# A change to a kernel

A Trainium2 kernel in Tile for eight cores. Each change is traced through the code before it is run; then its result is given, and at the end why.

## The inputs

From the reference program:

~~~python
kernel_name = 'mk_xattn_ffn_d1_seqx_r2_c2380f'
_drawn_inputs = setup_float32
def setup_float32(seed: int=0):
    np.random.seed(seed)
    _w = jnp.asarray
    def _rec_inputs():
        import jax
        import jax.numpy as jnp
        _rk = jax.random.key(0)
        x = -0.0003929 + 0.9999 * jax.random.normal(jax.random.fold_in(_rk, 1), (8, 512, 2048), jnp.float32)
        _lenS = 512 - jax.random.randint(jax.random.fold_in(_rk, 7), (8,), 0, max(1, 512 // 4) + 1, jnp.int32)
        _lenS2 = 512 - jax.random.randint(jax.random.fold_in(_rk, 8), (8,), 0, max(1, 512 // 4) + 1, jnp.int32)
        _ctx_4096P = jax.random.normal(jax.random.fold_in(_rk, 11), (8, 16, 2048), jnp.float32)
        _ctx_4096c = jax.random.dirichlet(jax.random.fold_in(_rk, 511), 0.3 * jnp.ones((16,), jnp.float32), (8, 512))
        _ctx_4096t = jnp.einsum('bsk,bkd->bsd', _ctx_4096c, _ctx_4096P)
        _ctx_4096t = _ctx_4096t * jax.lax.rsqrt(jnp.mean(jnp.square(_ctx_4096t)) + 1e-12) * 0.953939
        ctx_4096 = 2.81802e-05 + 1.00001 * (_ctx_4096t + 0.3 * jax.random.normal(jax.random.fold_in(_rk, 611), (8, 512, 2048), jnp.float32))
        return (x, ctx_4096)
    x, ctx_4096 = _rec_inputs()
    def _L0_xattn_setup():
        import jax, jax.numpy as jnp
        import numpy as np
        EMB_DIM = 256
        HEADS = 8
        key = jax.random.key(0)
        kq, kk, kv = jax.random.split(key, 3)
        B, C, N = (8, EMB_DIM, 2048)
        q = jax.random.normal(kq, (B, C, N), dtype=jnp.float32)
        k = jax.random.normal(kk, (B, C, N), dtype=jnp.float32)
        v = jax.random.normal(kv, (B, C, N), dtype=jnp.float32)
        return {'q': q, 'k': k, 'v': v}
    _L0_xattn_all = _L0_xattn_setup()
    _L0_xattn_in = {k: v for k, v in _L0_xattn_all.items() if k in ()}
    del _L0_xattn_all
    def _L0_ffn_setup():
        import jax, jax.numpy as jnp
        import numpy as np
        LORA_SCALE = 16.0 / jnp.sqrt(16.0)
        TOP_K = 2
        key = jax.random.key(0)
        k1, k2, k3, k4 = jax.random.split(key, 4)
        B_, S, D, O, E, R = (4, 1024, 2048, 2048, 4, 16)
        x = jax.random.normal(k1, (B_, S, D), dtype=jnp.float32)
        router_w = jax.random.normal(k2, (E, D), dtype=jnp.float32) * 0.02
        A = jax.random.normal(k3, (E, R, D), dtype=jnp.float32) * 0.02
        B = jax.random.normal(k4, (O,), dtype=jnp.float32)
        B = jax.random.normal(k4, (E, O, R), dtype=jnp.float32) * 0.02
        return {'x': x, 'router_w': router_w, 'A': A, 'B': B}
    _L0_ffn_all = _L0_ffn_setup()
    _L0_ffn_in = {k: v for k, v in _L0_ffn_all.items() if k in ('router_w', 'A', 'B')}
    del _L0_ffn_all
    return {'x': x, 'ctx_4096': ctx_4096, 'L0_ffn_router_w': _L0_ffn_in['router_w'], 'L0_ffn_A': _L0_ffn_in['A'], 'L0_ffn_B': _L0_ffn_in['B']}
def setup_float32(seed=0):
    import zlib
    import numpy as np
    out = dict(_drawn_inputs(seed))
    spreads = {}
    factors = {}
    for name, (base, spread) in spreads.items():
        noise = np.random.default_rng([zlib.crc32(name.encode()), seed]).standard_normal(out[name].shape)
        drawn = base * np.exp(spread * noise) if base else spread * noise
        out[name] = jnp.asarray(drawn.astype(out[name].dtype))
    for name, factor in factors.items():
        out[name] = (out[name] * factor).astype(out[name].dtype)
    return out
def setup_inputs():
    return {k: jnp.asarray(v).astype(jnp.bfloat16) for k, v in setup_float32(0).items()}
~~~

## The kernel

This version passes the check below.

~~~python
from concourse import mybir, bass
from concourse.libnrt import PhysicalAddress, get_dma_mask_from_physical, logical_to_physical_core_id
from concourse.masks import make_identity
BF = mybir.dt.bfloat16
F32 = mybir.dt.float32
OP = mybir.AluOpType
ACT = mybir.ActivationFunctionType
AX = mybir.AxisListType
P = 128
N = 2048
NB = 16
T = 4
E, R = 4, 16
ER = E * R
KW = E + ER
EPS = 1e-5
NSEM = 3
NWARM = 40
KPE = (0,)
def input_shard_spec():
    b = ("core_a", "core_b", "hbm")
    return {"x": (b, None, None), "ctx_4096": (b, None, None)}
def kernel(tc, ins, outs):
    nc = tc.nc
    xf = ins["x"].rearrange("a (t p) n -> (a t) p n", p=P)
    cf = ins["ctx_4096"].rearrange("a (t p) n -> (a t) p n", p=P)
    of = outs[0].rearrange("b (t p) n -> (b t) p n", p=P)
    V, S, G, PE = nc.vector, nc.scalar, nc.gpsimd, nc.tensor
    with (
        tc.sbuf_pool(name="const", bufs=1) as const,
        tc.sbuf_pool(name="io", bufs=1) as io,
        tc.sbuf_pool(name="work", bufs=2) as work,
        tc.sbuf_pool(name="small", bufs=3) as small,
        tc.psum_pool(name="ps_tp", bufs=2) as ps_tp,
        tc.psum_pool(name="ps_mm", bufs=3) as ps_mm,
        tc.psum_pool(name="ps_kv", bufs=1) as ps_kv,
        tc.psum_pool(name="ps_ga", bufs=1) as ps_ga,
        tc.psum_pool(name="ps_pj", bufs=1) as ps_pj,
    ):
        I32 = mybir.dt.int32
        xt = [io.tile([P, N], BF, name=f"x{t}") for t in range(T)]
        xT = [io.tile([P, NB, P], BF, name=f"xT{t}") for t in range(T)]
        cT = [io.tile([P, NB, P], BF, name=f"cT{t}") for t in range(T)]
        ct = [None] * T
        ot = xt
        recv = [[io.tile([P, N], BF, name=f"recv{r}_{t}") if r else None for t in range(T)] for r in range(8)]
        def load_x(t):
            nc.sync.dma_start(out=xt[t][:], in_=xf[t])
        def load_c(t):
            ct[t] = work.tile([P, N], BF, name="c")
            nc.sync.dma_start(out=ct[t][:], in_=cf[t])
        def load_xT(t):
            nc.sync.dma_start_transpose(out=xT[t][:], in_=xf[t])
        def load_cT(t):
            nc.sync.dma_start_transpose(out=cT[t][:], in_=cf[t])
        nc.sync.dma_start(out=xt[0][:, 0:1024], in_=xf[0][:, 0:1024])
        nc.sync.dma_start(out=xt[0][:, 1024:2048], in_=xf[0][:, 1024:2048])
        load_c(0)
        wrow = work.tile([P, N], BF, name="ekT")
        nc.sync.dma_start(out=wrow[0:E, :], in_=ins["L0_ffn_router_w"][:, :])
        nc.sync.dma_start(out=wrow[E:KW, :], in_=ins["L0_ffn_A"].rearrange("e r n -> (e r) n"))
        load_cT(0)
        load_xT(0)
        bnat = work.tile([P, E, N // P, R], BF, name="aT4", bufs=1)
        nc.sync.dma_start(out=bnat[:], in_=ins["L0_ffn_B"].rearrange("e (p j) r -> p e j r", p=P))
        load_xT(1)
        load_x(1)
        load_c(1)
        load_cT(1)
        for t in (2, 3):
            load_xT(t)
            load_cT(t)
        for t in (2, 3):
            load_x(t)
            load_c(t)
        ident = const.tile([P, P], BF, name="ident")
        make_identity(nc, ident[:])
        mhalf = const.tile([P, 1], F32, name="mhalf")
        G.memset(mhalf[:], -0.5)
        ones = const.tile([P, P], BF, name="ones")
        G.memset(ones[:], 1.0)
        mxn = [const.tile([P, P], BF, name=f"mxn{i}") for i in range(4)]
        gmp = [const.tile([P, P], BF, name=f"gm{i}") for i in range(2)]
        for m in mxn + gmp:
            G.memset(m[:], 0.0)
        sel = const.tile([P, 8, 2, 64], BF, name="sel")
        G.tensor_copy(
            out=sel[:],
            in_=ident[:, 0:16].rearrange("p (j g) -> p j g", g=2).unsqueeze(3).to_broadcast([P, 8, 2, 64]),
        )
        ones_bd = const.tile([P, P], BF, name="ones_bd")
        G.memset(ones_bd[:], 0.0)
        G.memset(ones_bd[0:64, 0:64], 1.0)
        G.memset(ones_bd[64:128, 64:128], 1.0)
        ones2 = const.tile([P, 2], BF, name="ones2")
        G.memset(ones2[:], 0.0)
        G.memset(ones2[0:64, 0:1], 1.0)
        G.memset(ones2[64:128, 1:2], 1.0)
        invn = const.tile([P, 1], BF, name="invn")
        G.memset(invn[:], 1.0 / N)
        GW = KW + 1
        wc = const.tile([P, NB, GW], BF, name="wc")
        G.memset(wc[:, :, KW:GW], 1.0 / N)
        l8 = [const.tile([P, 8], F32, name=f"l8_{i}") for i in range(2)]
        for i in range(2):
            G.memset(l8[i][:], -3.0e38)
        bT = const.tile([P, N], BF, name="bT")
        G.memset(bT[ER:P, :], 0.0)
        sumw = const.tile([P, KW], F32, name="sumw")
        bjer = const.tile([P, NB, E, R], BF, name="bjer")
        G.tensor_copy(out=bjer[:], in_=bnat[:].rearrange("p e j r -> p j e r"))
        def warmup(n):
            wu = ps_mm.tile([P, 512], F32, name="mm")
            for i in range(n):
                PE.matmul(wu[:, 0:P], lhsT=ident[:], rhs=ident[:], start=True, stop=True)
        def weights_w():
            for h in range(2):
                wp = ps_mm.tile([P, 8, P], BF, name="mm")
                for j in range(8):
                    PE.transpose(wp[:, j, 0:KW], wrow[0:KW, (h * 8 + j) * P : (h * 8 + j + 1) * P], ident[0:KW, 0:KW])
                S.copy(wc[:, h * 8 : h * 8 + 8, 0:KW], wp[:, :, 0:KW])
        def weights_b():
            sp = ps_pj.tile([P, 512], F32, name="pj")
            for j in range(NB):
                PE.matmul(sp[:, 0:KW], lhsT=ones[:], rhs=wc[:, j, 0:KW], start=(j == 0), stop=(j == NB - 1))
            S.copy(sumw[:], sp[:, 0:KW])
            bTv = bT[:].rearrange("k (p j) -> k j p", j=NB)
            for h in range(2):
                bp = ps_mm.tile([P, 8, P], BF, name="mm")
                for j in range(8):
                    PE.transpose(bp[0:ER, j, :], bjer[:, h * 8 + j].rearrange("p e r -> p (e r)"), ident[:])
                S.copy(bTv[0:ER, h * 8 : h * 8 + 8, :], bp[0:ER])
        class St:
            pass
        def moments(ga, sx, w):
            dg = small.tile([P, P], F32, name="dg", bufs=2)
            ss = small.tile([P, 1], F32, name="ss")
            V.scalar_tensor_tensor(out=dg[:], in0=ga, scalar=1.0 / N, in1=ident[:], op0=OP.mult, op1=OP.mult, accum_out=ss[:])
            nmean = small.tile([P, 1], F32, name="nmean", bufs=5)
            V.tensor_scalar(out=nmean[:], in0=sx, scalar1=-1.0, scalar2=None, op0=OP.mult)
            V.scalar_tensor_tensor(out=w, in0=sx, scalar=nmean[:], in1=ss[:], op0=OP.mult, op1=OP.add)
            V.tensor_scalar(out=w, in0=w, scalar1=0.0, scalar2=EPS, op0=OP.max, op1=OP.add)
            return nmean
        def rsqrt(w):
            y = small.tile([P, 1], F32, name="y")
            u = small.tile([P, 1], F32, name="u")
            hw = small.tile([P, 1], F32, name="hw")
            yi = y[:].bitcast(I32)
            V.tensor_scalar(out=yi, in0=w[:].bitcast(I32), scalar1=1, scalar2=None, op0=OP.logical_shift_right)
            V.tensor_scalar(out=hw[:], in0=w[:], scalar1=-0.5, scalar2=None, op0=OP.mult)
            V.tensor_scalar(out=yi, in0=yi, scalar1=-1, scalar2=0x5F3759DF, op0=OP.mult, op1=OP.add)
            for i in range(2):
                V.scalar_tensor_tensor(out=u[:], in0=y[:], scalar=y[:], in1=hw[:], op0=OP.mult, op1=OP.mult)
                V.scalar_tensor_tensor(out=y[:], in0=u[:], scalar=1.5, in1=y[:], op0=OP.add, op1=OP.mult)
            return y
        wln = const.tile([P, T], F32, name="wln")
        rln = const.tile([P, T], F32, name="rln")
        def st_bn(d):
            x = xt[d.t]
            st = small.tile([P, 4, V.BN_STATS_DIM], F32, name="st", bufs=1)
            for k in range(4):
                V.bn_stats(out=st[:, k, :], in_=x[:, k * 512 : (k + 1) * 512])
            d.mv = small.tile([P, V.BN_AGGR_DIM], F32, name="mv")
            V.bn_aggr(out=d.mv[:], in_=st[:])
            V.tensor_scalar(out=wln[:, d.t : d.t + 1], in0=d.mv[:, 1:2], scalar1=EPS, scalar2=None, op0=OP.add)
        def st_stats(d):
            t = d.t
            ga = ps_ga.tile([P, 512], F32, name="ga")
            pj = ps_pj.tile([P, 512], F32, name="pj")
            for b in range(NB):
                PE.matmul(ga[:, 0:P], lhsT=xT[t][:, b], rhs=xT[t][:, b], start=(b == 0), stop=(b == NB - 1))
                PE.matmul(pj[:, 0:1], lhsT=xT[t][:, b], rhs=invn[:], start=(b == 0), stop=(b == NB - 1))
            d.nmean = moments(ga[:, 0:P], pj[:, 0:1], wln[:, t : t + 1])
        def st_pow(lo, hi):
            G.tensor_tensor(out=rln[:, lo:hi], in0=wln[:, lo:hi], in1=mhalf[:].to_broadcast([P, hi - lo]), op=OP.pow)
        def st_q0(d):
            x = xt[d.t]
            V.tensor_scalar(out=x[:], in0=x[:], scalar1=d.mv[:, 0:1], scalar2=rln[:, d.t : d.t + 1], op0=OP.subtract, op1=OP.mult)
        def st_q(d):
            x, rstd = xt[d.t], rln[:, d.t : d.t + 1]
            nb = small.tile([P, 1], F32, name="nb")
            V.tensor_tensor(out=nb[:], in0=d.nmean[:], in1=rstd, op=OP.mult)
            for h in range(4):
                hs = slice(h * 512, (h + 1) * 512)
                S.activation(x[:, hs], x[:, hs], ACT.Identity, bias=nb[:], scale=rstd)
        def st_km1(d):
            c = ct[d.t]
            d.m1 = work.tile([P, 1024], BF, name="m1", bufs=1)
            V.tensor_tensor(out=d.m1[:, 0:1024], in0=c[:, 0:1024], in1=c[:, 1024:2048], op=OP.max)
        def st_km2(d):
            m1 = d.m1
            V.tensor_tensor(out=m1[:, 0:512], in0=m1[:, 0:512], in1=m1[:, 512:1024], op=OP.max)
            V.tensor_tensor(out=m1[:, 0:256], in0=m1[:, 0:256], in1=m1[:, 256:512], op=OP.max)
            km = small.tile([P, 1], F32, name="km")
            V.tensor_reduce(out=km[:], in_=m1[:, 0:256], axis=AX.X, op=OP.max, negate=True)
            d.dk = small.tile([P, P], BF, name="dk")
            V.tensor_scalar(out=d.dk[:], in0=ident[:], scalar1=km[:], scalar2=None, op0=OP.mult)
        def st_qmax(d, h):
            if h == 0:
                d.mT = [None, None]
            d.mT[h] = small.tile([P, P], BF, name=f"mT{h}")
            mx = mxn[(d.t % 2) * 2 + h]
            tp = ps_tp.tile([P, 8, P], BF, name="tp")
            for j in range(8):
                b = h * 8 + j
                PE.transpose(tp[:, j, :], xt[d.t][:, b * P : (b + 1) * P], ident[:])
            V.tensor_reduce(
                out=mx[:, 0:16].rearrange("p (j g) -> p j g", g=2),
                in_=tp[:].rearrange("p j (g c) -> p j g c", g=2),
                axis=AX.X, op=OP.max, negate=True,
            )
            PE.transpose(tp[:, 0, :], mx[:], ident[:])
            S.copy(d.mT[h][:], tp[:, 0, :])
        def st_ek(d):
            t = d.t
            d.kvp = kv = ps_kv.tile([P, 512], F32, name="kv")
            d.ekT = ekT = work.tile([P, NB, P], BF, name="ekT")
            if t in KPE:
                for k in range(4):
                    bs = slice(k * 4, (k + 1) * 4)
                    kp = ps_mm.tile([P, 512], F32, name="mm")
                    PE.matmul(kp[:], lhsT=ident[:], rhs=cT[t][:, bs, :], start=True, stop=False)
                    PE.matmul(kp[:], lhsT=ones[:], rhs=d.dk[:].unsqueeze(1).to_broadcast([P, 4, P]), start=False, stop=True)
                    S.activation(ekT[:, bs, :], kp[:].rearrange("p (j c) -> p j c", c=P), ACT.Exp)
            else:
                PE.matmul(kv[:, 384:512], lhsT=ones[:], rhs=d.dk[:], start=True, stop=True)
                mB = small.tile([P, P], BF, name="mB", bufs=2)
                S.copy(mB[:], kv[:, 384:512])
                for h in range(2):
                    bs = slice(h * 8, (h + 1) * 8)
                    V.tensor_tensor(
                        out=ekT[:, bs, :], in0=cT[t][:, bs, :], in1=mB[:].unsqueeze(1).to_broadcast([P, 8, P]), op=OP.add
                    )
                    S.activation(ekT[:, bs, :], ekT[:, bs, :], ACT.Exp)
        def st_kv(d):
            t, kv, ekT = d.t, d.kvp, d.ekT
            for b in range(NB):
                PE.matmul(kv[:, 0:P], lhsT=ekT[:, b, :], rhs=cT[t][:, b, :], start=(b == 0), stop=(b == NB - 1))
            for b in range(NB):
                PE.matmul(kv[:, P : P + 1], lhsT=ekT[:, b, :], rhs=ones[:, 0:1], start=(b == 0), stop=(b == NB - 1))
            kr = small.tile([P, 1], F32, name="kr")
            V.reciprocal(kr[:], kv[:, P : P + 1])
            d.kvs = small.tile([P, P], BF, name="kvs")
            V.scalar_tensor_tensor(out=d.kvs[:], in0=kv[:, 0:P], scalar=kr[:], in1=ones_bd[:], op0=OP.mult, op1=OP.mult)
        def st_sub(d):
            q = xt[d.t]
            for k in range(4):
                cs = slice(k * 512, (k + 1) * 512)
                sp = ps_mm.tile([P, 512], F32, name="mm")
                PE.matmul(sp[:], lhsT=ident[:], rhs=q[:, cs], start=True, stop=False)
                for j in range(4):
                    b = k * 4 + j
                    PE.matmul(
                        sp[:, j * P : (j + 1) * P],
                        lhsT=sel[:, b % 8].rearrange("p g c -> p (g c)"),
                        rhs=d.mT[b // 8][:], start=False, stop=(j == 3),
                    )
                S.activation(q[:, cs], sp[:], ACT.Exp)
        def st_attn(d):
            t, e = d.t, xt[d.t]
            rx = [None, None]
            aT = [None] * 4
            def sums(h):
                sc_ps = d.kvp[:, 256 + h * 16 : 272 + h * 16]
                for j in range(8):
                    b = h * 8 + j
                    PE.matmul(sc_ps[:, j * 2 : j * 2 + 2], lhsT=e[:, b * P : (b + 1) * P], rhs=ones2[:], start=True, stop=True)
                rx[h] = small.tile([P, 16], F32, name="rx")
                V.reciprocal(rx[h][:], sc_ps)
            def attn(k):
                ap = ps_mm.tile([P, 512], F32, name="mm")
                for j in range(4):
                    b = k * 4 + j
                    PE.matmul(ap[:, j * P : (j + 1) * P], lhsT=e[:, b * P : (b + 1) * P], rhs=d.kvs[:], start=True, stop=True)
                r0 = (k % 2) * 8
                aT[k] = work.tile([P, 4, P], BF, name="aT", bufs=4)
                V.tensor_tensor(
                    out=aT[k][:].rearrange("p b (g c) -> p (b g) c", g=2),
                    in0=ap[:].rearrange("p (b c) -> p b c", c=64),
                    in1=rx[k // 2][:, r0 : r0 + 8].unsqueeze(2).to_broadcast([P, 8, 64]), op=OP.mult,
                )
            def resid(k):
                bs = slice(k * 4, (k + 1) * 4)
                xp = ps_mm.tile([P, 512], F32, name="mm")
                PE.matmul(xp[:], lhsT=ident[:], rhs=aT[k][:], start=True, stop=False)
                PE.matmul(xp[:], lhsT=ident[:], rhs=xT[t][:, bs, :], start=False, stop=True)
                S.copy(xT[t][:, bs, :], xp[:].rearrange("p (j c) -> p j c", c=P))
            sums(0)
            attn(0)
            attn(1)
            sums(1)
            resid(0)
            attn(2)
            resid(1)
            attn(3)
            resid(2)
            resid(3)
        def st_gram(d):
            t = d.t
            d.ga = ps_ga.tile([P, 512], F32, name="ga")
            d.pj = ps_pj.tile([P, 512], F32, name="pj")
            for b in range(NB):
                PE.matmul(d.ga[:, 0:P], lhsT=xT[t][:, b], rhs=xT[t][:, b], start=(b == 0), stop=(b == NB - 1))
                PE.matmul(d.pj[:, 0:GW], lhsT=xT[t][:, b], rhs=wc[:, b, :], start=(b == 0), stop=(b == NB - 1))
        def st_gates1(d):
            pj = d.pj
            w = small.tile([P, 1], F32, name="w")
            nmean = moments(d.ga[:, 0:P], pj[:, KW:GW], w[:])
            l = l8[d.t % 2]
            V.scalar_tensor_tensor(out=l[:, 0:E], in0=sumw[:, 0:E], scalar=nmean[:], in1=pj[:, 0:E], op0=OP.mult, op1=OP.add)
            d.r2 = r2 = rsqrt(w)
            d.top = top = small.tile([P, 8], F32, name="top")
            V.max(out=top[:], in_=l[:])
            ntop = small.tile([P, 1], F32, name="ntop")
            V.scalar_tensor_tensor(out=ntop[:], in0=top[:, 0:1], scalar=-1.0, in1=r2[:], op0=OP.mult, op1=OP.mult)
            d.eg = small.tile([P, E], F32, name="eg")
            S.activation(d.eg[:], l[:, 0:E], ACT.Exp, bias=ntop[:], scale=r2[:])
            d.hm = small.tile([P, ER], F32, name="hm", bufs=2)
            V.scalar_tensor_tensor(out=d.hm[:], in0=sumw[:, E:KW], scalar=nmean[:], in1=pj[:, E:KW], op0=OP.mult, op1=OP.add)
        def st_gates2(d):
            l = l8[d.t % 2]
            g = small.tile([P, E], F32, name="g")
            gs = small.tile([P, 1], F32, name="gs")
            V.scalar_tensor_tensor(
                out=g[:], in0=l[:, 0:E], scalar=d.top[:, 1:2], in1=d.eg[:], op0=OP.is_ge, op1=OP.mult, accum_out=gs[:]
            )
            sc = small.tile([P, 1], F32, name="sc")
            V.reciprocal(sc[:], gs[:])
            V.scalar_tensor_tensor(out=sc[:], in0=d.r2[:], scalar=4.0, in1=sc[:], op0=OP.mult, op1=OP.mult)
            gm = gmp[d.t % 2]
            V.scalar_tensor_tensor(
                out=gm[:, 0:ER].rearrange("p (e r) -> p e r", e=E),
                in0=d.hm[:].rearrange("p (e r) -> p e r", e=E), scalar=sc[:],
                in1=g[:].unsqueeze(2).to_broadcast([P, E, R]), op0=OP.mult, op1=OP.mult,
            )
            gp = d.pj[:, 256:320].bitcast(BF)
            PE.transpose(gp, gm[:], ident[:])
            d.gT = small.tile([P, P], BF, name="gT")
            S.copy(d.gT[:], gp)
        def st_out(d):
            t = d.t
            for k in range(4):
                cs = slice(k * 512, (k + 1) * 512)
                fp = ps_tp.tile([P, 512], F32, name="tp")
                PE.matmul(fp[:], lhsT=d.gT[:], rhs=bT[:, cs], start=True, stop=False)
                for j in range(4):
                    PE.matmul(fp[:, j * P : (j + 1) * P], lhsT=xT[t][:, k * 4 + j], rhs=ident[:], start=False, stop=(j == 3))
                S.copy(ot[t][:, cs], fp[:])
        ds = []
        for t in range(T):
            d = St()
            d.t = t
            ds.append(d)
        with tc.manual_schedule(engines={mybir.EngineType.DVE}):
            warmup(NWARM)
            weights_w()
            st_bn(ds[0])
            st_pow(0, 1)
            st_km1(ds[0])
            st_q0(ds[0])
            st_km2(ds[0])
            st_qmax(ds[0], 0)
            st_qmax(ds[0], 1)
            st_ek(ds[0])
            st_sub(ds[0])
            st_km1(ds[1])
            st_km2(ds[1])
            st_kv(ds[0])
            st_stats(ds[1])
            st_pow(1, 2)
            st_attn(ds[0])
            weights_b()
            st_gram(ds[0])
            st_q(ds[1])
            for t in range(T):
                nx = ds[t + 1] if t + 1 < T else None
                if nx:
                    st_ek(nx)
                st_gates1(ds[t])
                if nx:
                    st_qmax(nx, 0)
                st_gates2(ds[t])
                if nx:
                    st_qmax(nx, 1)
                    if t + 2 < T:
                        st_km1(ds[t + 2])
                        st_km2(ds[t + 2])
                    st_kv(nx)
                    st_sub(nx)
                    if t == 0:
                        st_stats(ds[2])
                        st_stats(ds[3])
                        st_pow(2, 4)
                    if t + 2 < T:
                        st_q(ds[t + 2])
                    st_out(ds[t])
                    st_attn(nx)
                    st_gram(nx)
                else:
                    st_out(ds[t])
        shared = [recv[r][t][:] for r in range(1, 8) for t in range(T)]
        groups = [[1], [2, 3], [4, 5, 6, 7]]
        with tc.collective(replica_groups=[list(range(8))], shared_outs=shared, sems=NSEM * T) as cc:
            for arm in tc.SwitchCoreId([mybir.EngineType.Pool, mybir.EngineType.SP], n=512):
                rank = arm.logical % 8
                if rank == 0:
                    cc.wait_entry_barrier(synchronizes=shared)
                    for t in range(T):
                        nc.sync.dma_start(out=of[t], in_=ot[t][:])
                        for gi, grp in enumerate(groups):
                            n = 0
                            for r in grp:
                                src = logical_to_physical_core_id(arm.logical + r, arm.node_id_4, trn_type="TRN2")
                                n += get_dma_mask_from_physical(src, arm.pa.phys).bit_count()
                            cc.wait_inc(cc.sems[t * NSEM + gi], n, acquire=[recv[r][t][:] for r in grp])
                            for r in grp:
                                nc.sync.dma_start(out=of[r * T + t], in_=recv[r][t][:])
                else:
                    dphys = logical_to_physical_core_id(arm.logical - rank, arm.node_id_4, trn_type="TRN2")
                    dst = PhysicalAddress.from_phys(dphys)
                    mask = get_dma_mask_from_physical(arm.pa.phys, dphys)
                    gi = next(i for i, grp in enumerate(groups) if rank in grp)
                    for t in range(T):
                        cc.remote_dma(
                            recv[rank][t][:], ot[t][:], remote_sem=cc.sems[t * NSEM + gi],
                            pid=dst.pnc, routing_id=dst.rid, dma_engine_mask=mask,
                        )
~~~

## The check

Each version is built for the chip and then run in the instruction-level simulator with its race detector on. The run must end, and the outputs must be finite and agree with the reference within bounds. A version can fail by a data race, a semaphore race, a deadlock, NaN or inf, wrong values, a read of memory that it has not written, or a refusal by the build. The simulator fills memory that was never written with NaN and refuses most reads of bytes that still belong to an earlier tile. Tile gives a tile its slot at its first write; tiles of one tag take their slots in the order in which the code first writes them, while other ready work may be reordered; a deadlock over slots is found when the kernel is built.

## Change 1, to the kernel above

~~~diff
--- before.py
+++ after.py
@@ -1,4 +1,4 @@
-from concourse import mybir, bass
+from concourse import mybir
 from concourse.libnrt import PhysicalAddress, get_dma_mask_from_physical, logical_to_physical_core_id
 from concourse.masks import make_identity
 BF = mybir.dt.bfloat16
@@ -16,7 +16,6 @@
 EPS = 1e-5
 NSEM = 3
 NWARM = 40
-KPE = (0,)
 def input_shard_spec():
     b = ("core_a", "core_b", "hbm")
     return {"x": (b, None, None), "ctx_4096": (b, None, None)}
@@ -46,33 +45,27 @@
         recv = [[io.tile([P, N], BF, name=f"recv{r}_{t}") if r else None for t in range(T)] for r in range(8)]
         def load_x(t):
             nc.sync.dma_start(out=xt[t][:], in_=xf[t])
-        def load_c(t):
-            ct[t] = work.tile([P, N], BF, name="c")
-            nc.sync.dma_start(out=ct[t][:], in_=cf[t])
         def load_xT(t):
             nc.sync.dma_start_transpose(out=xT[t][:], in_=xf[t])
         def load_cT(t):
             nc.sync.dma_start_transpose(out=cT[t][:], in_=cf[t])
         nc.sync.dma_start(out=xt[0][:, 0:1024], in_=xf[0][:, 0:1024])
         nc.sync.dma_start(out=xt[0][:, 1024:2048], in_=xf[0][:, 1024:2048])
-        load_c(0)
+        load_cT(0)
         wrow = work.tile([P, N], BF, name="ekT")
         nc.sync.dma_start(out=wrow[0:E, :], in_=ins["L0_ffn_router_w"][:, :])
         nc.sync.dma_start(out=wrow[E:KW, :], in_=ins["L0_ffn_A"].rearrange("e r n -> (e r) n"))
-        load_cT(0)
+        load_xT(1)
         load_xT(0)
-        bnat = work.tile([P, E, N // P, R], BF, name="aT4", bufs=1)
+        load_x(1)
+        load_cT(1)
+        bnat = work.tile([P, E, N // P, R], BF, name="bnat", bufs=1)
         nc.sync.dma_start(out=bnat[:], in_=ins["L0_ffn_B"].rearrange("e (p j) r -> p e j r", p=P))
-        load_xT(1)
-        load_x(1)
-        load_c(1)
-        load_cT(1)
-        for t in (2, 3):
-            load_xT(t)
-            load_cT(t)
-        for t in (2, 3):
-            load_x(t)
-            load_c(t)
+        load_xT(2)
+        load_cT(2)
+        load_x(2)
+        load_xT(3)
+        load_cT(3)
         ident = const.tile([P, P], BF, name="ident")
         make_identity(nc, ident[:])
         mhalf = const.tile([P, 1], F32, name="mhalf")
@@ -141,18 +134,16 @@
             V.scalar_tensor_tensor(out=w, in0=sx, scalar=nmean[:], in1=ss[:], op0=OP.mult, op1=OP.add)
             V.tensor_scalar(out=w, in0=w, scalar1=0.0, scalar2=EPS, op0=OP.max, op1=OP.add)
             return nmean
-        def rsqrt(w):
-            y = small.tile([P, 1], F32, name="y")
+        def rsqrt(w, y):
             u = small.tile([P, 1], F32, name="u")
             hw = small.tile([P, 1], F32, name="hw")
-            yi = y[:].bitcast(I32)
-            V.tensor_scalar(out=yi, in0=w[:].bitcast(I32), scalar1=1, scalar2=None, op0=OP.logical_shift_right)
-            V.tensor_scalar(out=hw[:], in0=w[:], scalar1=-0.5, scalar2=None, op0=OP.mult)
+            yi = y.bitcast(I32)
+            V.tensor_scalar(out=yi, in0=w.bitcast(I32), scalar1=1, scalar2=None, op0=OP.logical_shift_right)
+            V.tensor_scalar(out=hw[:], in0=w, scalar1=-0.5, scalar2=None, op0=OP.mult)
             V.tensor_scalar(out=yi, in0=yi, scalar1=-1, scalar2=0x5F3759DF, op0=OP.mult, op1=OP.add)
             for i in range(2):
-                V.scalar_tensor_tensor(out=u[:], in0=y[:], scalar=y[:], in1=hw[:], op0=OP.mult, op1=OP.mult)
-                V.scalar_tensor_tensor(out=y[:], in0=u[:], scalar=1.5, in1=y[:], op0=OP.add, op1=OP.mult)
-            return y
+                V.scalar_tensor_tensor(out=u[:], in0=y, scalar=y, in1=hw[:], op0=OP.mult, op1=OP.mult)
+                V.scalar_tensor_tensor(out=y, in0=u[:], scalar=1.5, in1=y, op0=OP.add, op1=OP.mult)
         wln = const.tile([P, T], F32, name="wln")
         rln = const.tile([P, T], F32, name="rln")
         def st_bn(d):
@@ -166,11 +157,11 @@
         def st_stats(d):
             t = d.t
             ga = ps_ga.tile([P, 512], F32, name="ga")
-            pj = ps_pj.tile([P, 512], F32, name="pj")
             for b in range(NB):
                 PE.matmul(ga[:, 0:P], lhsT=xT[t][:, b], rhs=xT[t][:, b], start=(b == 0), stop=(b == NB - 1))
-                PE.matmul(pj[:, 0:1], lhsT=xT[t][:, b], rhs=invn[:], start=(b == 0), stop=(b == NB - 1))
-            d.nmean = moments(ga[:, 0:P], pj[:, 0:1], wln[:, t : t + 1])
+            for b in range(NB):
+                PE.matmul(ga[:, P : P + 1], lhsT=xT[t][:, b], rhs=invn[:], start=(b == 0), stop=(b == NB - 1))
+            d.nmean = moments(ga[:, 0:P], ga[:, P : P + 1], wln[:, t : t + 1])
         def st_pow(lo, hi):
             G.tensor_tensor(out=rln[:, lo:hi], in0=wln[:, lo:hi], in1=mhalf[:].to_broadcast([P, hi - lo]), op=OP.pow)
         def st_q0(d):
@@ -180,126 +171,124 @@
             x, rstd = xt[d.t], rln[:, d.t : d.t + 1]
             nb = small.tile([P, 1], F32, name="nb")
             V.tensor_tensor(out=nb[:], in0=d.nmean[:], in1=rstd, op=OP.mult)
-            for h in range(4):
-                hs = slice(h * 512, (h + 1) * 512)
-                S.activation(x[:, hs], x[:, hs], ACT.Identity, bias=nb[:], scale=rstd)
+            V.tensor_scalar(out=x[:, 0:1024], in0=x[:, 0:1024], scalar1=rstd, scalar2=nb[:], op0=OP.mult, op1=OP.add)
+            S.activation(x[:, 1024:2048], x[:, 1024:2048], ACT.Identity, bias=nb[:], scale=rstd)
         def st_km1(d):
-            c = ct[d.t]
-            d.m1 = work.tile([P, 1024], BF, name="m1", bufs=1)
-            V.tensor_tensor(out=d.m1[:, 0:1024], in0=c[:, 0:1024], in1=c[:, 1024:2048], op=OP.max)
+            c = cT[d.t]
+            d.m1 = work.tile([P, 8, P], BF, name="m1", bufs=1)
+            V.tensor_tensor(out=d.m1[:], in0=c[:, 0:8], in1=c[:, 8:16], op=OP.max)
         def st_km2(d):
             m1 = d.m1
-            V.tensor_tensor(out=m1[:, 0:512], in0=m1[:, 0:512], in1=m1[:, 512:1024], op=OP.max)
-            V.tensor_tensor(out=m1[:, 0:256], in0=m1[:, 0:256], in1=m1[:, 256:512], op=OP.max)
+            V.tensor_tensor(out=m1[:, 0:4], in0=m1[:, 0:4], in1=m1[:, 4:8], op=OP.max)
+            V.tensor_tensor(out=m1[:, 0:2], in0=m1[:, 0:2], in1=m1[:, 2:4], op=OP.max)
+            V.tensor_tensor(out=m1[:, 0:1], in0=m1[:, 0:1], in1=m1[:, 1:2], op=OP.max)
+        def st_km3(d, host):
+            kp = host.kvp[:, 320:384].bitcast(BF)
+            PE.transpose(kp, d.m1[:, 0], ident[:])
             km = small.tile([P, 1], F32, name="km")
-            V.tensor_reduce(out=km[:], in_=m1[:, 0:256], axis=AX.X, op=OP.max, negate=True)
+            V.tensor_reduce(out=km[:], in_=kp, axis=AX.X, op=OP.max, negate=True)
             d.dk = small.tile([P, P], BF, name="dk")
             V.tensor_scalar(out=d.dk[:], in0=ident[:], scalar1=km[:], scalar2=None, op0=OP.mult)
-        def st_qmax(d, h):
+        def st_mB(d, host):
+            PE.matmul(host.kvp[:, 384:512], lhsT=ones[:], rhs=d.dk[:], start=True, stop=True)
+            d.mB = small.tile([P, P], BF, name="mB", bufs=2)
+            S.copy(d.mB[:], host.kvp[:, 384:512])
+        def st_qT(d, h):
             if h == 0:
-                d.mT = [None, None]
+                d.mT, d.tp = [None, None], [None, None]
             d.mT[h] = small.tile([P, P], BF, name=f"mT{h}")
-            mx = mxn[(d.t % 2) * 2 + h]
-            tp = ps_tp.tile([P, 8, P], BF, name="tp")
+            d.tp[h] = ps_tp.tile([P, 8, P], BF, name="tp")
             for j in range(8):
                 b = h * 8 + j
-                PE.transpose(tp[:, j, :], xt[d.t][:, b * P : (b + 1) * P], ident[:])
+                PE.transpose(d.tp[h][:, j, :], xt[d.t][:, b * P : (b + 1) * P], ident[:])
+        def st_mx(d, h):
+            mx = mxn[(d.t % 2) * 2 + h]
             V.tensor_reduce(
                 out=mx[:, 0:16].rearrange("p (j g) -> p j g", g=2),
-                in_=tp[:].rearrange("p j (g c) -> p j g c", g=2),
+                in_=d.tp[h][:].rearrange("p j (g c) -> p j g c", g=2),
                 axis=AX.X, op=OP.max, negate=True,
             )
-            PE.transpose(tp[:, 0, :], mx[:], ident[:])
-            S.copy(d.mT[h][:], tp[:, 0, :])
+        def st_mT(d, h):
+            mx = mxn[(d.t % 2) * 2 + h]
+            PE.transpose(d.tp[h][:, 0, :], mx[:], ident[:])
+            S.copy(d.mT[h][:], d.tp[h][:, 0, :])
+        def st_kvp(d):
+            d.kvp = ps_kv.tile([P, 512], F32, name="kv")
+            d.ekT = work.tile([P, NB, P], BF, name="ekT")
+        def st_ek_pe(d, k):
+            bs = slice(k * 4, (k + 1) * 4)
+            kp = ps_mm.tile([P, 512], F32, name="mm")
+            PE.matmul(kp[:], lhsT=ident[:], rhs=cT[d.t][:, bs, :], start=True, stop=False)
+            PE.matmul(kp[:], lhsT=ones[:], rhs=d.dk[:].unsqueeze(1).to_broadcast([P, 4, P]), start=False, stop=True)
+            S.activation(d.ekT[:, bs, :], kp[:].rearrange("p (j c) -> p j c", c=P), ACT.Exp)
         def st_ek(d):
-            t = d.t
-            d.kvp = kv = ps_kv.tile([P, 512], F32, name="kv")
-            d.ekT = ekT = work.tile([P, NB, P], BF, name="ekT")
-            if t in KPE:
-                for k in range(4):
-                    bs = slice(k * 4, (k + 1) * 4)
-                    kp = ps_mm.tile([P, 512], F32, name="mm")
-                    PE.matmul(kp[:], lhsT=ident[:], rhs=cT[t][:, bs, :], start=True, stop=False)
-                    PE.matmul(kp[:], lhsT=ones[:], rhs=d.dk[:].unsqueeze(1).to_broadcast([P, 4, P]), start=False, stop=True)
-                    S.activation(ekT[:, bs, :], kp[:].rearrange("p (j c) -> p j c", c=P), ACT.Exp)
-            else:
-                PE.matmul(kv[:, 384:512], lhsT=ones[:], rhs=d.dk[:], start=True, stop=True)
-                mB = small.tile([P, P], BF, name="mB", bufs=2)
-                S.copy(mB[:], kv[:, 384:512])
-                for h in range(2):
-                    bs = slice(h * 8, (h + 1) * 8)
-                    V.tensor_tensor(
-                        out=ekT[:, bs, :], in0=cT[t][:, bs, :], in1=mB[:].unsqueeze(1).to_broadcast([P, 8, P]), op=OP.add
-                    )
-                    S.activation(ekT[:, bs, :], ekT[:, bs, :], ACT.Exp)
+            for h in range(2):
+                bs = slice(h * 8, (h + 1) * 8)
+                V.tensor_tensor(
+                    out=d.ekT[:, bs, :], in0=cT[d.t][:, bs, :], in1=d.mB[:].unsqueeze(1).to_broadcast([P, 8, P]), op=OP.add
+                )
+                S.activation(d.ekT[:, bs, :], d.ekT[:, bs, :], ACT.Exp)
         def st_kv(d):
             t, kv, ekT = d.t, d.kvp, d.ekT
             for b in range(NB):
                 PE.matmul(kv[:, 0:P], lhsT=ekT[:, b, :], rhs=cT[t][:, b, :], start=(b == 0), stop=(b == NB - 1))
             for b in range(NB):
                 PE.matmul(kv[:, P : P + 1], lhsT=ekT[:, b, :], rhs=ones[:, 0:1], start=(b == 0), stop=(b == NB - 1))
+        def st_kvs(d):
             kr = small.tile([P, 1], F32, name="kr")
-            V.reciprocal(kr[:], kv[:, P : P + 1])
+            V.reciprocal(kr[:], d.kvp[:, P : P + 1])
             d.kvs = small.tile([P, P], BF, name="kvs")
-            V.scalar_tensor_tensor(out=d.kvs[:], in0=kv[:, 0:P], scalar=kr[:], in1=ones_bd[:], op0=OP.mult, op1=OP.mult)
-        def st_sub(d):
+            V.scalar_tensor_tensor(out=d.kvs[:], in0=d.kvp[:, 0:P], scalar=kr[:], in1=ones_bd[:], op0=OP.mult, op1=OP.mult)
+        def st_sub(d, k):
             q = xt[d.t]
-            for k in range(4):
-                cs = slice(k * 512, (k + 1) * 512)
-                sp = ps_mm.tile([P, 512], F32, name="mm")
-                PE.matmul(sp[:], lhsT=ident[:], rhs=q[:, cs], start=True, stop=False)
-                for j in range(4):
-                    b = k * 4 + j
-                    PE.matmul(
-                        sp[:, j * P : (j + 1) * P],
-                        lhsT=sel[:, b % 8].rearrange("p g c -> p (g c)"),
-                        rhs=d.mT[b // 8][:], start=False, stop=(j == 3),
-                    )
-                S.activation(q[:, cs], sp[:], ACT.Exp)
-        def st_attn(d):
-            t, e = d.t, xt[d.t]
-            rx = [None, None]
-            aT = [None] * 4
-            def sums(h):
-                sc_ps = d.kvp[:, 256 + h * 16 : 272 + h * 16]
-                for j in range(8):
-                    b = h * 8 + j
-                    PE.matmul(sc_ps[:, j * 2 : j * 2 + 2], lhsT=e[:, b * P : (b + 1) * P], rhs=ones2[:], start=True, stop=True)
-                rx[h] = small.tile([P, 16], F32, name="rx")
-                V.reciprocal(rx[h][:], sc_ps)
-            def attn(k):
-                ap = ps_mm.tile([P, 512], F32, name="mm")
-                for j in range(4):
-                    b = k * 4 + j
-                    PE.matmul(ap[:, j * P : (j + 1) * P], lhsT=e[:, b * P : (b + 1) * P], rhs=d.kvs[:], start=True, stop=True)
-                r0 = (k % 2) * 8
-                aT[k] = work.tile([P, 4, P], BF, name="aT", bufs=4)
-                V.tensor_tensor(
-                    out=aT[k][:].rearrange("p b (g c) -> p (b g) c", g=2),
-                    in0=ap[:].rearrange("p (b c) -> p b c", c=64),
-                    in1=rx[k // 2][:, r0 : r0 + 8].unsqueeze(2).to_broadcast([P, 8, 64]), op=OP.mult,
+            cs = slice(k * 512, (k + 1) * 512)
+            sp = ps_mm.tile([P, 512], F32, name="mm")
+            PE.matmul(sp[:], lhsT=ident[:], rhs=q[:, cs], start=True, stop=False)
+            for j in range(4):
+                b = k * 4 + j
+                PE.matmul(
+                    sp[:, j * P : (j + 1) * P],
+                    lhsT=sel[:, b % 8].rearrange("p g c -> p (g c)"),
+                    rhs=d.mT[b // 8][:], start=False, stop=(j == 3),
                 )
-            def resid(k):
-                bs = slice(k * 4, (k + 1) * 4)
-                xp = ps_mm.tile([P, 512], F32, name="mm")
-                PE.matmul(xp[:], lhsT=ident[:], rhs=aT[k][:], start=True, stop=False)
-                PE.matmul(xp[:], lhsT=ident[:], rhs=xT[t][:, bs, :], start=False, stop=True)
-                S.copy(xT[t][:, bs, :], xp[:].rearrange("p (j c) -> p j c", c=P))
-            sums(0)
-            attn(0)
-            attn(1)
-            sums(1)
-            resid(0)
-            attn(2)
-            resid(1)
-            attn(3)
-            resid(2)
-            resid(3)
-        def st_gram(d):
+            S.activation(q[:, cs], sp[:], ACT.Exp)
+        def st_sums(d, h):
+            if h == 0:
+                d.rx, d.aT = [None, None], [None] * 4
+            sc_ps = d.kvp[:, 256 + h * 16 : 272 + h * 16]
+            e = xt[d.t]
+            for j in range(8):
+                b = h * 8 + j
+                PE.matmul(sc_ps[:, j * 2 : j * 2 + 2], lhsT=e[:, b * P : (b + 1) * P], rhs=ones2[:], start=True, stop=True)
+            d.rx[h] = small.tile([P, 16], F32, name="rx")
+        def st_rx(d, h):
+            V.reciprocal(d.rx[h][:], d.kvp[:, 256 + h * 16 : 272 + h * 16])
+        def st_attn(d, k):
+            e = xt[d.t]
+            ap = ps_mm.tile([P, 512], F32, name="mm")
+            for j in range(4):
+                b = k * 4 + j
+                PE.matmul(ap[:, j * P : (j + 1) * P], lhsT=e[:, b * P : (b + 1) * P], rhs=d.kvs[:], start=True, stop=True)
+            r0 = (k % 2) * 8
+            d.aT[k] = work.tile([P, 4, P], BF, name="aT", bufs=4)
+            V.tensor_tensor(
+                out=d.aT[k][:].rearrange("p b (g c) -> p (b g) c", g=2),
+                in0=ap[:].rearrange("p (b c) -> p b c", c=64),
+                in1=d.rx[k // 2][:, r0 : r0 + 8].unsqueeze(2).to_broadcast([P, 8, 64]), op=OP.mult,
+            )
+        def st_resid(d, k):
             t = d.t
-            d.ga = ps_ga.tile([P, 512], F32, name="ga")
-            d.pj = ps_pj.tile([P, 512], F32, name="pj")
-            for b in range(NB):
+            bs = slice(k * 4, (k + 1) * 4)
+            xp = ps_mm.tile([P, 512], F32, name="mm")
+            PE.matmul(xp[:], lhsT=ident[:], rhs=xT[t][:, bs, :], start=True, stop=False)
+            PE.matmul(xp[:], lhsT=ident[:], rhs=d.aT[k][:], start=False, stop=True)
+            S.copy(xT[t][:, bs, :], xp[:].rearrange("p (j c) -> p j c", c=P))
+        def st_gram(d, k):
+            t = d.t
+            if k == 0:
+                d.ga = ps_ga.tile([P, 512], F32, name="ga")
+                d.pj = ps_pj.tile([P, 512], F32, name="pj")
+            for b in range(k * 4, k * 4 + 4):
                 PE.matmul(d.ga[:, 0:P], lhsT=xT[t][:, b], rhs=xT[t][:, b], start=(b == 0), stop=(b == NB - 1))
                 PE.matmul(d.pj[:, 0:GW], lhsT=xT[t][:, b], rhs=wc[:, b, :], start=(b == 0), stop=(b == NB - 1))
         def st_gates1(d):
@@ -308,7 +297,8 @@
             nmean = moments(d.ga[:, 0:P], pj[:, KW:GW], w[:])
             l = l8[d.t % 2]
             V.scalar_tensor_tensor(out=l[:, 0:E], in0=sumw[:, 0:E], scalar=nmean[:], in1=pj[:, 0:E], op0=OP.mult, op1=OP.add)
-            d.r2 = r2 = rsqrt(w)
+            d.r2 = r2 = small.tile([P, 1], F32, name="r2")
+            rsqrt(w[:], r2[:])
             d.top = top = small.tile([P, 8], F32, name="top")
             V.max(out=top[:], in_=l[:])
             ntop = small.tile([P, 1], F32, name="ntop")
@@ -333,71 +323,133 @@
                 in0=d.hm[:].rearrange("p (e r) -> p e r", e=E), scalar=sc[:],
                 in1=g[:].unsqueeze(2).to_broadcast([P, E, R]), op0=OP.mult, op1=OP.mult,
             )
+        def st_gT(d):
             gp = d.pj[:, 256:320].bitcast(BF)
-            PE.transpose(gp, gm[:], ident[:])
+            PE.transpose(gp, gmp[d.t % 2][:], ident[:])
             d.gT = small.tile([P, P], BF, name="gT")
             S.copy(d.gT[:], gp)
-        def st_out(d):
+        def st_out(d, k):
             t = d.t
-            for k in range(4):
-                cs = slice(k * 512, (k + 1) * 512)
-                fp = ps_tp.tile([P, 512], F32, name="tp")
-                PE.matmul(fp[:], lhsT=d.gT[:], rhs=bT[:, cs], start=True, stop=False)
-                for j in range(4):
-                    PE.matmul(fp[:, j * P : (j + 1) * P], lhsT=xT[t][:, k * 4 + j], rhs=ident[:], start=False, stop=(j == 3))
-                S.copy(ot[t][:, cs], fp[:])
+            cs = slice(k * 512, (k + 1) * 512)
+            fp = ps_tp.tile([P, 512], F32, name="tp")
+            PE.matmul(fp[:], lhsT=d.gT[:], rhs=bT[:, cs], start=True, stop=False)
+            for j in range(4):
+                PE.matmul(fp[:, j * P : (j + 1) * P], lhsT=xT[t][:, k * 4 + j], rhs=ident[:], start=False, stop=(j == 3))
+            S.copy(ot[t][:, cs], fp[:])
         ds = []
         for t in range(T):
             d = St()
             d.t = t
             ds.append(d)
-        with tc.manual_schedule(engines={mybir.EngineType.DVE}):
+        def attention(d, mid):
+            st_kvs(d)
+            st_rx(d, 0)
+            st_attn(d, 0)
+            st_attn(d, 1)
+            mid()
+            st_resid(d, 0)
+            st_rx(d, 1)
+            st_attn(d, 2)
+            st_resid(d, 1)
+            st_attn(d, 3)
+            st_gram(d, 0)
+            st_resid(d, 2)
+            st_gram(d, 1)
+            st_resid(d, 3)
+        ENG = mybir.EngineType
+        with tc.manual_schedule(engines={ENG.DVE, ENG.PE, ENG.Activation}):
+            d0, d1, d2, d3 = ds
             warmup(NWARM)
+            st_bn(d0)
+            st_pow(0, 1)
+            st_kvp(d0)
             weights_w()
-            st_bn(ds[0])
-            st_pow(0, 1)
-            st_km1(ds[0])
-            st_q0(ds[0])
-            st_km2(ds[0])
-            st_qmax(ds[0], 0)
-            st_qmax(ds[0], 1)
-            st_ek(ds[0])
-            st_sub(ds[0])
-            st_km1(ds[1])
-            st_km2(ds[1])
-            st_kv(ds[0])
-            st_stats(ds[1])
+            st_km1(d0)
+            st_q0(d0)
+            st_km2(d0)
+            st_qT(d0, 0)
+            st_qT(d0, 1)
+            st_km3(d0, d0)
+            st_mx(d0, 0)
+            st_ek_pe(d0, 0)
+            st_ek_pe(d0, 1)
+            st_mT(d0, 0)
+            st_ek_pe(d0, 2)
+            st_mx(d0, 1)
+            st_ek_pe(d0, 3)
+            st_sub(d0, 0)
+            st_sub(d0, 1)
+            st_mT(d0, 1)
+            st_kv(d0)
+            st_sub(d0, 2)
+            st_stats(d1)
             st_pow(1, 2)
-            st_attn(ds[0])
+            st_sums(d0, 0)
+            st_sub(d0, 3)
+            st_sums(d0, 1)
+            def mid0():
+                st_q(d1)
+            attention(d0, mid0)
+            st_km1(d1)
+            st_km2(d1)
+            st_km3(d1, d0)
+            st_mB(d1, d0)
             weights_b()
-            st_gram(ds[0])
-            st_q(ds[1])
+            st_gram(d0, 2)
+            st_gram(d0, 3)
             for t in range(T):
-                nx = ds[t + 1] if t + 1 < T else None
-                if nx:
-                    st_ek(nx)
-                st_gates1(ds[t])
-                if nx:
-                    st_qmax(nx, 0)
-                st_gates2(ds[t])
-                if nx:
-                    st_qmax(nx, 1)
-                    if t + 2 < T:
-                        st_km1(ds[t + 2])
-                        st_km2(ds[t + 2])
-                    st_kv(nx)
-                    st_sub(nx)
+                d = ds[t]
+                n = ds[t + 1] if t + 1 < T else None
+                m = ds[t + 2] if t + 2 < T else None
+                if n:
+                    st_kvp(n)
+                    st_ek(n)
+                    st_qT(n, 0)
+                    st_qT(n, 1)
+                st_gates1(d)
+                if n:
+                    st_mx(n, 0)
+                    st_mT(n, 0)
+                    st_kv(n)
+                st_gates2(d)
+                if n:
+                    st_sub(n, 0)
+                    st_sub(n, 1)
+                st_gT(d)
+                if n:
+                    st_mx(n, 1)
+                    st_mT(n, 1)
+                    if m:
+                        st_km1(m)
+                    st_sums(n, 0)
+                st_out(d, 0)
+                st_out(d, 1)
+                if n:
+                    st_sub(n, 2)
+                    st_sub(n, 3)
+                st_out(d, 2)
+                st_out(d, 3)
+                if n:
+                    st_sums(n, 1)
                     if t == 0:
-                        st_stats(ds[2])
-                        st_stats(ds[3])
-                        st_pow(2, 4)
-                    if t + 2 < T:
-                        st_q(ds[t + 2])
-                    st_out(ds[t])
-                    st_attn(nx)
-                    st_gram(nx)
-                else:
-                    st_out(ds[t])
+                        st_stats(d2)
+                        st_pow(2, 3)
+                        load_x(3)
+                    def mid():
+                        if m:
+                            st_km2(m)
+                            st_km3(m, n)
+                            st_mB(m, n)
+                    attention(n, mid)
+                    if t == 0:
+                        st_q(d2)
+                    if t == 1:
+                        st_q(d3)
+                    st_gram(n, 2)
+                    st_gram(n, 3)
+                    if t == 0:
+                        st_stats(d3)
+                        rsqrt(wln[:, 3:4], rln[:, 3:4])
         shared = [recv[r][t][:] for r in range(1, 8) for t in range(T)]
         groups = [[1], [2, 3], [4, 5, 6, 7]]
         with tc.collective(replica_groups=[list(range(8))], shared_outs=shared, sems=NSEM * T) as cc:
~~~

### Trace

1. Hunks in order.
 - The `bass` import and `KPE` go.
 - `load_c` goes. Loads are reordered, `bnat`'s tag is renamed from `aT4` to `bnat`, and `load_x(3)` moves into the loop.
 - `rsqrt(w, y)` writes a caller's AP.
 - `st_stats` drops its `pj` tile and puts the row mean in `ga[:, P:P+1]`.
 - `st_q` is split between Vector and Scalar.
 - `st_km1/2/3` take the key maximum from `cT`, with a transpose into `kvp[:, 320:384]`. `st_mB` uses `kvp[:, 384:512]`.
 - `st_qmax` becomes `st_qT`, `st_mx`, `st_mT` on tag `tp`. `st_ek`, `st_kv`, `st_sub`, the attention stages, `st_gram` and `st_out` are cut into pieces.
 - `manual_schedule` now covers DVE, PE and Activation, with a new emission order. The pools are untouched: `ps_ga`, `ps_pj` and `ps_kv` have `bufs=1`, `ps_tp` 2, `ps_mm` 3, together 8 banks.

2. Removed names. Does anything still use `bass`, `KPE` or `load_c`? The printed code uses `bass` nowhere else, `KPE` was read only in the old `st_ek`, and every `load_c` call is deleted. `ct` stays as an unused list. Closed.

3. Key maximum. Does the max over `cT` equal the old `km`? `cT[t]` is `[P, NB, P]`, indexed by column-in-block, block and row. `st_km1` folds 16 blocks to 8, and `st_km2` folds 8 to 4, 2 and 1. `m1[:, 0]` then holds, per column-in-block, the maximum over blocks for 128 rows. `PE.transpose(kp, d.m1[:, 0], ident[:])` puts rows on partitions, and the reduce over 128 finishes it. `kvp[:, 320:384]` is 64 fp32, 256 bytes, hence 128 bf16, which matches the transpose. The paired words are aligned. Values agree.

4. The `kv` bank. Could the transpose clear bits under an open group? The Trainium skill's PSUM page says a 2-byte transpose clears the bank's bits as `first_mm` does. `st_kv` issues its 16 plus 16 matmuls with nothing between them on PE, now in program order. `st_km3(m, n)` in `mid` follows `st_kv(n)`, and each `st_sums` matmul is a complete group. No partial sum is open.

5. `st_stats` shares one bank between two groups. Does the second `start=True` harm the first? The two loops are now sequential, so the `0:P` group has finished when the `P:P+1` group clears bits; data stays. Closed by the split `for b` loops.

6. `rsqrt` on APs. `y.bitcast(I32)` with `y = rln[:, 3:4]` is a `[P, 1]` fp32 column at byte 12, 4-byte aligned. `wln[:, 3:4]` is written by `moments` in `st_stats(d3)` before the call. Legal and initialised.

7. `rx` and `kvp` across iterations. `st_sums` only names `d.rx[h]`; its first write is in `st_rx`. `st_kvp(n)` likewise names tiles, with the first write of `n.kvp` in `st_kv(n)` for `n` = d1, d2, d3. By then the previous host's reads (`st_kvs`, `st_rx`, the `km` reduce, the `mB` copy) are all emitted earlier. Slot turnover for `kv` is sound.

8. `pj` slot, first rounds. Tag `pj` has one slot. Who writes it first? `st_stats` no longer does. `attention(d0, mid0)` calls `st_gram(d0, 0)` after `st_attn(d, 3)`. At `k == 0` this makes `d.pj` and writes it with `PE.matmul(d.pj[:, 0:GW], ...)` for b = 0..3; `st_gram(d0, 1)` continues with b = 4..7. So d0's `pj` holds the only slot, half accumulated.

9. What follows on PE? After `attention` come `st_km1(d1)`, `st_km2(d1)`, `st_km3(d1, d0)`, `st_mB(d1, d0)` and then `weights_b()`. Its first line is `sp = ps_pj.tile([P, 512], F32, name="pj")`, and its first instruction is `PE.matmul(sp[:, 0:KW], ..., start=(j == 0), ...)`, the first write of a second `pj` tile. That write needs the slot from step 8.

10. When is d0's `pj` released? Its release depends on all accessors: `st_gram(d0, 2)` (b = 8..11), `st_gram(d0, 3)` (b = 12..15), the reads in `st_gates1(d0)`, and `st_gT(d0)` writing and copying `d.pj[:, 256:320]`. All are emitted after `weights_b()`.

11. Could PE run `st_gram(d0, 2)` ahead of `sp`? Before the change PE was not in the manual set. Now `engines={ENG.DVE, ENG.PE, ENG.Activation}` keeps PE in written order, and tiles of one tag are first written in code order. So `sp`'s matmul waits for d0's `pj`, whose next matmuls sit behind it on PE. There is also a data loop: `st_gates1(d0)` reads `sumw`, filled from `sp`. The old order called `weights_b()` before `st_gram(ds[0])`, which avoided this. The cycle has no exit.

12. `ga` slot at t = 0, as a second place. `st_stats(d2)` comes before `attention(d1, mid)`, after `st_gates1(d0)` has read d0's `ga`, and its own `ga` is read by `moments` at once. That one turns over. Then `st_gram(d1, 0..3)` fills d1's `ga`, and `st_stats(d3)` asks for another `ga` tile. d1's `ga` is read only in `st_gates1(d1)` at t = 1.

13. On DVE, `moments` of d3 stands before `st_gates1(d1)`. It waits for d3's matmuls, which wait for the slot that `st_gates1(d1)` would free. With one buffer and DVE in order, this is a second cycle, independent of step 11. The old code placed both `st_stats` calls before `st_gram(nx)`.

14. Remaining places. `tp`: `st_qT(n, 0)` and `st_qT(n, 1)` take both slots, `st_mT(n, 1)` ends the second, and `st_out` asks afterwards; no cycle. `mm`: `st_attn(d, 0)` and `st_attn(d, 1)` are emptied by DVE before `st_resid` needs more than three, with `st_kvs` and `st_rx(d, 0)` ahead of them. `aT` has four buffers for four pieces. The collective is unchanged.

15. Weighing. Arithmetic and operand rules held in steps 3 to 6. Two slot cycles remain, each certain under the fixed engine order. The first met is `weights_b()` asking for the single `pj` slot in the middle of d0's gram accumulation; the `ga` cycle of d3's stats would follow. Slot deadlocks are found when the kernel is built, before any value is produced. The forecast is a deadlock.

Verdict before the run: it deadlocks (chance of passing: 2 in 100).

### Result

The version deadlocked.

~~~text
concourse.bass_interp.DeadlockException: Deadlock detected!
Tile pj_555 (needed by I-556, InstMatmult from kernel.py::118) is waiting for a slot of tag 'pj' (without tag= or offset=, a tile's tag is its name) of pool 'ps_pj' (bufs=1); all of that tag's slots are held by pj_517.
If the tiles on a line above must be live at the same time, raise bufs= for their tag or give some of them another tag.
Core 0, ins I-557, InstMatmult from kernel.py::118 deadlocked waiting for instruction I-556, InstMatmult from kernel.py::118 to start in instruction I-557
Core 0, ins I-558, InstMatmult from kernel.py::118 deadlocked waiting for instruction I-557, InstMatmult from kernel.py::118 to start in instruction I-558
Core 0, ins I-566, InstMatmult from kernel.py::118 deadlocked waiting for instruction I-565, InstMatmult from kernels/tile_own_5
~~~

## Trying a fix

Steps 8 to 11 found it: pj_517 is d0's half-finished gram tile, pj_555 is `sp` of `weights_b()`, and I-556 its first matmul. The last printed line is cut. Steps 12 and 13 give the `ga` cycle. Both requests must precede the gram that takes their slot.

~~~diff
--- before.py
+++ after.py
@@ -388,4 +388,5 @@
             st_sub(d0, 3)
             st_sums(d0, 1)
+            weights_b()
             def mid0():
                 st_q(d1)
@@ -395,5 +396,4 @@
             st_km3(d1, d0)
             st_mB(d1, d0)
-            weights_b()
             st_gram(d0, 2)
             st_gram(d0, 3)
@@ -434,4 +434,5 @@
                     if t == 0:
                         st_stats(d2)
+                        st_stats(d3)
                         st_pow(2, 3)
                         load_x(3)
@@ -449,5 +450,4 @@
                     st_gram(n, 3)
                     if t == 0:
-                        st_stats(d3)
                         rsqrt(wln[:, 3:4], rln[:, 3:4])
         shared = [recv[r][t][:] for r in range(1, 8) for t in range(T)]
~~~

`sp` is emptied by the `sumw` copy before `st_gram(d0, 0)` asks for `pj`. The `ga` tiles of d2 and d3 are each emptied by `moments` before `st_gram(d1, 0)`. The `nmean` tag needs at most five tiles up to `st_q(d3)`, and five slots exist. `weights_b()` takes two `mm` tiles that Activation empties in order. The remaining risk is a fault in values or in the new piecewise order that the deadlock hid. Chance of passing: 86 in 100.

The patched version passed the check.

The pass confirms that the two moved requests let the ordering finish and keep values in bounds, though the patched version was not run on a chip. It cures the fault for the check, but neither move was tested alone. Only the `sp` part had to move: the `bT` transposes now also stand before d0's attention and need `bnat` there. "Both requests must precede" is false for `ga`: `st_stats(d3)` could also follow `st_gates1(d1)`.

## Why change 1 failed

A slot is freed only after the last access of its tile, and with `bufs=1` a second tile of that tag waits for this. The slot rule is in the message's list of held slots and the engine order is in the code.

Before the change `weights_b()` stood ahead of `st_gram(ds[0])`, after the `moments` that read the earlier `pj`, and both later `st_stats` calls stood ahead of `st_gram(nx)`.

On a chip. The build stops while the instructions are being ordered, so no program exists and nothing reaches a chip.

The trace in hindsight. Steps 8 to 11 decided it, and they hold. The message does not test step 11's engine order alone. `st_gates1(d0)` reads both d0's `pj` and `sumw`, so the loop through `sumw` would block the build even if `st_gram(d0, 2)` ran first.

The second cycle, of steps 12 and 13, is not in the printed message. The patched version removed both cycles in one run, so its pass does not test that one by itself. By the code it was real: on VectorE, d3's `moments` stood before the `st_gates1(d1)` that would free `ga`. In the patched version `st_stats(d3)` follows `st_stats(d2)`, before `attention(n, mid)` opens d1's gram.

To carry over. When a change fixes an engine's order and splits an accumulation into pieces, list for each `bufs=1` tag every tile's first write and last access in written order. If another tile's first write stands before the held tile's last access on the same in-order engine, it can never start. The same happens across engines where the waiting tile's reader stands before the held tile's last reader on one in-order engine, as with `ga`. Follow the data too: if a reader of the held tile needs a result of the waiting tile, reordering after the held tile's first write does not help; the waiting tile must be written and released before it, or have a slot of its own.
